# A change to a kernel

A Trainium2 kernel in Tile for eight cores. Each change is traced through the code before it is run; then its result is given, and at the end why.

## The inputs

From the reference program:

~~~python
kernel_name = 'mk_conv_preact_d2_conv_nchw256_d268d0'
~~~

The reference program's inputs, by name, type and shape, before any split over the cores:

~~~text
x: bfloat16 [32, 256, 32, 32]
L0_conv_weight: bfloat16 [256, 256, 3, 3]
L0_conv_bias: bfloat16 [256]
L1_conv_w1: bfloat16 [64, 256]
L1_conv_bn_gamma: bfloat16 [64]
L1_conv_bn_beta: bfloat16 [64]
L1_conv_bn_mean: bfloat16 [64]
L1_conv_bn_var: bfloat16 [64]
L1_conv_w2: bfloat16 [784, 64]
L1_conv_b2: bfloat16 [784]
~~~

## The kernel

This version passes the check below.

~~~python
import numpy as np
import concourse.bass as bass
from concourse import mybir
from concourse import replica_groups as RG
from concourse.libnrt import PhysicalAddress
BF = mybir.dt.bfloat16
F16 = mybir.dt.float16
F32 = mybir.dt.float32
AF = mybir.ActivationFunctionType
ALU = mybir.AluOpType
NI = 4
HW = 1024
RB, CB = 11, 4
NW = RB * CB
PS = 24
Q = 126
def input_shard_spec():
    return {"x": (("core_a", "core_b", "hbm"), None, None, None)}
def kernel(tc, ins, outs):
    nc = tc.nc
    out = outs[0]
    x = ins["x"]
    gmat = np.zeros((128, 128), np.float32)
    for c in range(128):
        gmat[c, (c // 8) * 8:(c // 8) * 8 + 8] = 1.0 / 8.0
    par = (np.arange(128) // 16) % 2
    const = np.concatenate([gmat, (par == 0)[:, None], (par == 1)[:, None], np.eye(128)], axis=1).astype(np.float32)
    const_d = nc.inline_tensor(const)
    with tc.tile_pool(name="land", bufs=1, space=bass.MemoryType.DRAM) as dpool, \
            tc.sbuf_pool(name="persist", bufs=1) as pp, \
            tc.sbuf_pool(name="work", bufs=2) as wk, \
            tc.psum_pool(name="ps_mm", bufs=2) as ps_mm, \
            tc.psum_pool(name="ps_x", bufs=1) as ps_x, \
            tc.psum_pool(name="ps_gen", bufs=4) as ps_gen, \
            tc.psum_pool(name="ps_c", bufs=1) as ps_c:
        land = [dpool.tile([8, 256, HW], BF, name=f"land{i}") for i in range(NI)]
        xt = [pp.tile([128, 2, HW], BF, name=f"x{i}") for i in range(NI)]
        with tc.collective(replica_groups=[list(range(8))], shared_outs=[l[:] for l in land], sems=NI) as cc:
            cst = pp.tile([128, 258], F32, name="cst")
            nc.sync.dma_start(out=xt[0][:], in_=x[0].rearrange("(h c) y w -> c h (y w)", h=2))
            nc.scalar.dma_start(out=cst[:], in_=const_d[:])
            wraw = [pp.tile([128, 2304], BF, name=f"wraw{i}") for i in range(2)]
            wv = ins["L0_conv_weight"]
            for oh in range(2):
                eng = nc.scalar if oh else nc.sync
                eng.dma_start(out=wraw[oh][:], in_=wv[oh * 128:(oh + 1) * 128].rearrange("o c i j -> o (c i j)"))
            for i in range(1, NI):
                nc.sync.dma_start(out=xt[i][:], in_=x[i].rearrange("(h c) y w -> c h (y w)", h=2))
            w1raw = pp.tile([128, 256], BF, name="w1raw")
            w2raw = pp.tile([98, 8, 128], BF, name="w2raw")
            b2raw = pp.tile([16, 49], BF, name="b2raw")
            cbb = pp.tile([128, 2], BF, name="cbb")
            bnb = pp.tile([128, 4], BF, name="bnb")
            with nc.allow_non_contiguous_dma(reason="small parameter loads"):
                nc.scalar.dma_start(out=cbb[:], in_=ins["L0_conv_bias"].rearrange("(h c) -> c h", h=2))
                for d in range(2):
                    nc.scalar.dma_start(out=w1raw[64 * d:64 * d + 64, :], in_=ins["L1_conv_w1"][:, :])
                    nc.scalar.dma_start(out=w2raw[:, :, 64 * d:64 * d + 64],
                                        in_=ins["L1_conv_w2"].rearrange("(t r) o -> r t o", r=98))
                    for n, nm in enumerate(("bn_gamma", "bn_beta", "bn_mean", "bn_var")):
                        nc.scalar.dma_start(out=bnb[64 * d:64 * d + 64, n:n + 1],
                                            in_=ins["L1_conv_" + nm].rearrange("(c o) -> c o", o=1))
                nc.scalar.dma_start(out=b2raw[:], in_=ins["L1_conv_b2"].rearrange("(g k) -> g k", g=16))
            gm = cst[:, 0:128]
            m0, m1 = cst[:, 128:129], cst[:, 129:130]
            eps = pp.tile([128, 1], F32, name="eps")
            nc.vector.memset(eps[:], 1e-5)
            warm = pp.tile([128, 1], F32, name="warm")
            nc.scalar.activation(warm[:], eps[:], AF.Sqrt)
            ident = pp.tile([128, 128], BF, name="ident")
            nc.vector.tensor_copy(ident[:], cst[:, 130:258])
            cbias = pp.tile([128, 2], F32, name="cbias")
            nc.vector.tensor_copy(cbias[:], cbb[:])
            apad = [pp.tile([128, 2, 34, 34], F16, name=f"apad{i}") for i in range(2)]
            zpad = [pp.tile([128, 2, CB, 39, 14], BF, name=f"zpad{i}") for i in range(2)]
            yt = [pp.tile([128, CB, 33, 8], BF, name=f"yt{i}") for i in range(2)]
            for t in apad:
                nc.gpsimd.memset(t[:], 0.0)
            for t in zpad:
                nc.gpsimd.memset(t[:], 0.0)
            for t in yt:
                nc.gpsimd.memset(t[:, :, 32, :], 0.0)
            wp = pp.tile([128, 16, 168], BF, name="wp")
            nc.gpsimd.memset(wp[:], 0.0)
            bp = pp.tile([16, 168], BF, name="bp")
            nc.gpsimd.memset(bp[:], 0.0)
            def stats(src, tag):
                st = wk.tile([128, 2, 2, 6], F32, name="st" + tag)
                mv = wk.tile([128, 2, 2], F32, name="mv" + tag)
                for h in range(2):
                    for k in range(2):
                        nc.vector.bn_stats(st[:, h, k, :], src[:, h, 512 * k:512 * k + 512])
                    nc.vector.bn_aggr(mv[:, h, :], st[:, h, :, :])
                sq = wk.tile([128, 2], F32, name="sq" + tag)
                nc.vector.tensor_tensor(sq[:], mv[:, :, 0], mv[:, :, 0], ALU.mult)
                nc.vector.tensor_tensor(mv[:, :, 1], mv[:, :, 1], sq[:], ALU.add)
                ps = ps_mm.tile([128, 512], F32, name="mm")
                nc.tensor.matmul(ps[:, 0:4], gm, mv[:].rearrange("p h s -> p (h s)"), start=True, stop=True)
                gv = wk.tile([128, 2, 2], F32, name="gv" + tag)
                nc.vector.tensor_copy(gv[:].rearrange("p h s -> p (h s)"), ps[:, 0:4])
                sc = wk.tile([128, 2, 2], F32, name="sc" + tag)
                nc.vector.tensor_tensor(sq[:], gv[:, :, 0], gv[:, :, 0], ALU.mult)
                nc.vector.tensor_tensor(sq[:], gv[:, :, 1], sq[:], ALU.subtract)
                nc.vector.tensor_scalar(sq[:], sq[:], 0.0, None, ALU.max)
                nc.scalar.activation(sq[:], sq[:], AF.Sqrt, bias=eps[:, 0:1])
                nc.vector.reciprocal(sc[:, :, 0], sq[:])
                nc.vector.scalar_tensor_tensor(sc[:, :, 1], gv[:, :, 0], -1.0, sc[:, :, 0], ALU.mult, ALU.mult)
                return sc
            wT = pp.tile([128, 2, 9, 256], F16, name="wT")
            def prep_conv_w():
                for ch in range(2):
                    for t0 in range(0, 9, 4):
                        n = min(4, 9 - t0)
                        ps = ps_gen.tile([128, 4, 256], BF, name="gen")
                        for t in range(n):
                            for oh in range(2):
                                src = wraw[oh][:].rearrange("o (c t) -> o c t", t=9)[:, ch * 128:ch * 128 + 128, t0 + t]
                                nc.tensor.transpose(ps[:, t, oh * 128:oh * 128 + 128], src, ident[:])
                        nc.vector.tensor_scalar(wT[:, ch, t0:t0 + n, :], ps[:, 0:n, :], 65504.0, -65504.0, ALU.min, ALU.max)
            w1T = pp.tile([128, 2, 128], BF, name="w1T")
            bnsc = pp.tile([128, 2], F32, name="bnsc")
            ab = pp.tile([Q, 16, PS], BF, name="ab")
            def prep_involution():
                ps = ps_gen.tile([128, 4, 256], BF, name="gen")
                for h in range(2):
                    nc.tensor.transpose(ps[:, 0, h * 128:h * 128 + 128], w1raw[:, h * 128:h * 128 + 128], ident[:])
                nc.vector.tensor_copy(w1T[:].rearrange("p h o -> p (h o)"), ps[:, 0, :])
                ps = ps_gen.tile([128, 1024], BF, name="gen")
                for t in range(8):
                    nc.tensor.transpose(ps[:, 98 * t:98 * t + 98], w2raw[:, t, :], ident[0:98, 0:98])
                nc.vector.tensor_copy(wp[:].rearrange("p g (a b) -> p g a b", b=14)[:, :, 2:9, 7:14], ps[:, 0:784].rearrange("p (g i j) -> p g i j", g=16, i=7))
                nc.vector.tensor_copy(bp[:].rearrange("p (a b) -> p a b", b=14)[:, 2:9, 7:14], b2raw[:].rearrange("g (i j) -> g i j", i=7))
                ps = ps_gen.tile([128, 512], F32, name="gen")
                for r in range(3):
                    for s in range(8):
                        nc.tensor.matmul(ps[0:Q, (r * 8 + s) * 16:(r * 8 + s) * 16 + 16],
                                         bp[:, 14 * (2 - r) + 7 - s:14 * (2 - r) + 7 - s + Q], ident[0:16, 0:16], start=True, stop=True)
                nc.vector.tensor_copy(ab[:].rearrange("p g s -> p s g"), ps[0:Q, 0:384].rearrange("p (s g) -> p s g", g=16))
                bnf = pp.tile([128, 4], F32, name="bnf")
                nc.vector.tensor_copy(bnf[:], bnb[:])
                sd = pp.tile([128, 2], F32, name="sd")
                nc.scalar.activation(sd[:, 0:1], bnf[:, 3:4], AF.Sqrt, bias=eps[:, 0:1])
                nc.vector.reciprocal(sd[:, 1:2], sd[:, 0:1])
                nc.vector.tensor_tensor(bnsc[:, 0:1], bnf[:, 0:1], sd[:, 1:2], ALU.mult)
                nc.vector.tensor_tensor(sd[:, 0:1], bnf[:, 2:3], bnsc[:, 0:1], ALU.mult)
                nc.vector.tensor_tensor(bnsc[:, 1:2], bnf[:, 1:2], sd[:, 0:1], ALU.subtract)
            def pre_stage(i):
                X = xt[i]
                sc = stats(X, "a")
                for h in range(2):
                    nc.scalar.activation(apad[i % 2][:, h, 1:33, 1:33], X[:, h, :].rearrange("p (y w) -> p y w", y=32),
                                         AF.Identity, bias=sc[:, h, 1:2], scale=sc[:, h, 0:1])
            def conv_steps(i, oh):
                X = xt[i]
                ap = apad[i % 2]
                for rh in range(2):
                    ps = ps_mm.tile([128, 512], F32, name="mm")
                    n = 0
                    for ch in range(2):
                        for t in range(9):
                            ti, tj = t // 3, t % 3
                            nc.tensor.matmul(ps[:], wT[:, ch, t, oh * 128:oh * 128 + 128],
                                             ap[:, ch, 16 * rh + ti:16 * rh + ti + 16, tj:tj + 32],
                                             start=(n == 0), stop=(n == 17))
                            n += 1
                            if n % 3 == 0 and n < 18:
                                yield
                    q = wk.tile([128, 512], F16, name="q")
                    nc.vector.tensor_scalar(q[:], ps[:], 65504.0, -65504.0, ALU.min, ALU.max)
                    xs = X[:, oh, 512 * rh:512 * rh + 512]
                    nc.vector.scalar_tensor_tensor(xs, q[:], cbias[:, oh:oh + 1], xs, ALU.add, ALU.add)
                    yield
            def gen_steps(i, h, A, xw):
                X = xt[i]
                zp = zpad[i % 2]
                y = yt[i % 2]
                if h == 0:
                    sc = stats(X, "b")
                    for hh in range(2):
                        xr = X[:, hh, :].rearrange("p (y w) -> p y w", y=32)
                        for cb in range(CB):
                            lo, hi = max(0, 8 * cb - 3), min(32, 8 * cb + 11)
                            o = zp[:, hh, cb, 3:35, lo - 8 * cb + 3:hi - 8 * cb + 3]
                            nc.vector.tensor_scalar(o, xr[:, :, lo:hi], sc[:, hh, 0:1], sc[:, hh, 1:2], ALU.mult, ALU.add)
                    for rh in range(2):
                        ps = ps_mm.tile([128, 512], F32, name="mm")
                        for hh in range(2):
                            nc.tensor.matmul(ps[:], w1T[:, hh, :], zp[:, hh, :, 3 + 16 * rh:19 + 16 * rh, 3:11],
                                             start=(hh == 0), stop=(hh == 1))
                        nc.scalar.activation(y[:, :, 16 * rh:16 * rh + 16, :], ps[:].rearrange("p (c y w) -> p c y w", c=CB, y=16),
                                             AF.Relu, bias=bnsc[:, 1:2], scale=bnsc[:, 0:1])
                    yield
                for bp2 in range(2):
                    px = ps_x.tile([128, 2, CB, 128], BF, name="px")
                    for u in range(2):
                        blk = 2 * bp2 + u
                        for cb in range(CB):
                            nc.tensor.transpose(px[0:Q, u, cb, :], zp[:, h, cb, 9 * blk:9 * blk + 9, :].rearrange("p a b -> p (a b)"), ident[:])
                    nc.vector.tensor_copy(xw[0:Q, 0, 2 * bp2:2 * bp2 + 2], px[0:Q])
                    yield
                nc.sync.dma_start(out=xw[0:84, 1, 0:4], in_=xw[42:126, 0, 0:4])
                nc.sync.dma_start(out=xw[84:126, 1, 0:3], in_=xw[0:42, 0, 1:4])
                nc.sync.dma_start(out=xw[0:42, 2, 0:3], in_=xw[84:126, 0, 0:3])
                nc.sync.dma_start(out=xw[42:126, 2, 0:3], in_=xw[0:84, 0, 1:4])
                yv = y[:].rearrange("o cb (rb r) s -> o r s rb cb", r=3)
                Af = A[:].rearrange("q g s w -> q (g s) w")
                chunks = [(k, min(11, 192 - k)) for k in range(0, 192, 11)]
                for c0 in range(0, len(chunks), 2):
                    pair = chunks[c0:c0 + 2]
                    tiles = [ps_gen.tile([128, 11, NW], F32, name="gen") for _ in pair]
                    for j in range(11):
                        for u, (k0, n) in enumerate(pair):
                            if j >= n:
                                continue
                            g, s = divmod(k0 + j, PS)
                            r, s = divmod(s, 8)
                            lo = 64 * u
                            nc.tensor.matmul(tiles[u][0:Q, j, :],
                                             wp[lo:lo + 64, 8 * h + g, 14 * (2 - r) + 7 - s:14 * (2 - r) + 7 - s + Q],
                                             yv[lo:lo + 64, r, s, :, :], start=True, stop=True)
                    for u, (k0, n) in enumerate(pair):
                        if i == NI - 1 and u == 1:
                            nc.vector.tensor_copy(Af[:, k0:k0 + n, :], tiles[u][0:Q, 0:n, :])
                        else:
                            nc.scalar.copy(Af[:, k0:k0 + n, :], tiles[u][0:Q, 0:n, :])
                    yield
            def con_steps(i, h, A, xw):
                X = xt[i]
                for r0 in range(0, RB, 2):
                    nr = min(2, RB - r0)
                    pc = ps_c.tile([128, 2, 6, 32], F32, name="pc")
                    for rb in range(r0, r0 + nr):
                        for cb in range(CB):
                            w = rb * CB + cb
                            for t in range(4):
                                o = pc[32 * t:32 * t + 32, :, 3 * (rb - r0):3 * (rb - r0) + 3, 8 * cb:8 * cb + 8]
                                l = xw[0:Q, rb % 3, rb // 3, cb, 32 * t:32 * t + 32]
                                nc.tensor.matmul(o, l, ab[:, 8 * h + 2 * t:8 * h + 2 * t + 2, :], start=True, stop=False,
                                                 tile_position=(0, 32 * t))
                            for t in range(4):
                                o = pc[32 * t:32 * t + 32, :, 3 * (rb - r0):3 * (rb - r0) + 3, 8 * cb:8 * cb + 8]
                                l = xw[0:Q, rb % 3, rb // 3, cb, 32 * t:32 * t + 32]
                                nc.tensor.matmul(o, l, A[:, 2 * t:2 * t + 2, :, w], start=False, stop=True,
                                                 tile_position=(0, 32 * t))
                    rows = min(6, 32 - 3 * r0)
                    tt = wk.tile([128, 192], F32, name="tt", bufs=3)
                    xs = X[:, h, 96 * r0:96 * r0 + 32 * rows]
                    nc.vector.scalar_tensor_tensor(tt[:, 0:32 * rows], pc[:, 0, 0:rows, :].rearrange("p r c -> p (r c)"), m0, xs, ALU.mult, ALU.add)
                    nc.vector.scalar_tensor_tensor(xs, pc[:, 1, 0:rows, :].rearrange("p r c -> p (r c)"), m1, tt[:, 0:32 * rows], ALU.mult, ALU.add)
                    yield
            def merge(*streams):
                live = [[g, n, 0] for g, n in streams if g is not None]
                while live:
                    live.sort(key=lambda e: (e[2] + 0.5) / e[1])
                    e = live[0]
                    if next(e[0], StopIteration) is StopIteration:
                        live.remove(e)
                    else:
                        e[2] += 1
            def run(f, *a):
                f(*a)
                return
                yield
            xw = [pp.tile([128, 3, 4, CB, 128], BF, name=f"xw{k}") for k in range(2)]
            for k in range(2):
                nc.gpsimd.memset(xw[k][64:128, 1, 3], 0.0)
            pre_stage(0)
            prep_conv_w()
            merge((conv_steps(0, 0), 12))
            prep_involution()
            pre_stage(1)
            merge((conv_steps(0, 1), 12))
            prev = None
            for i in range(NI):
                for h in range(2):
                    A = wk.tile([Q, 8, PS, NW], BF, name="A", bufs=3)
                    nxt = conv_steps(i + 1, h) if i + 1 < NI else None
                    pre = run(pre_stage, i + 2) if (h == 1 and i + 2 < NI) else None
                    con = con_steps(*prev) if prev else None
                    merge((gen_steps(i, h, A, xw[h]), 12), (con, 6), (nxt, 12), (pre, 1))
                    prev = (i, h, A, xw[h])
            merge((con_steps(*prev), 6))
            for arm in tc.SwitchCoreId([mybir.EngineType.Pool], n=128):
                r = arm.logical % 8
                base = arm.logical - r
                p0 = RG.logical_to_physical_core_id(base, 0)
                pa = PhysicalAddress.from_phys(p0, node_id=0)
                if r != 0:
                    mask = RG.get_dma_mask_from_physical(arm.pa.phys, p0)
                    for i in range(NI):
                        cc.remote_dma(land[i][r].rearrange("(h p) x -> p h x", h=2), xt[i][:],
                                      remote_sem=cc.sems[i], pid=pa.pnc, routing_id=pa.rid, dma_engine_mask=mask)
                else:
                    cc.wait_entry_barrier(synchronizes=[l[:] for l in land])
                    tot = sum(bin(RG.get_dma_mask_from_physical(RG.logical_to_physical_core_id(base + c, 0), p0)).count("1")
                              for c in range(1, 8))
                    ov = out.rearrange("(r i) c y w -> i r c (y w)", i=NI)
                    for i in range(NI):
                        nc.gpsimd.dma_start(ov[i, 0].rearrange("(h p) x -> p h x", h=2), xt[i][:])
                        cc.wait_inc(cc.sems[i], tot, acquire=[land[i][:]])
                        nc.gpsimd.dma_start(ov[i, 1:8], land[i][1:8])
~~~

## The check

Each version is built for the chip and then run in the instruction-level simulator with its race detector on. The run must end, and the outputs must be finite and agree with the reference within bounds. A version can fail by a data race, a semaphore race, a deadlock, NaN or inf, wrong values, a read of memory that it has not written, or a refusal by the build. The simulator fills memory that was never written with NaN and refuses most reads of bytes that still belong to an earlier tile. Tile gives a tile its slot at its first write; tiles of one tag take their slots in the order in which the code first writes them, while other ready work may be reordered; a deadlock over slots is found when the kernel is built.

## Change 1, to the kernel above

~~~diff
--- before.py
+++ after.py
@@ -2,6 +2,7 @@
 import concourse.bass as bass
 from concourse import mybir
 from concourse import replica_groups as RG
+from concourse.dve_ops import TENSOR_ADD_SAT
 from concourse.libnrt import PhysicalAddress
 BF = mybir.dt.bfloat16
 F16 = mybir.dt.float16
@@ -14,8 +15,18 @@
 NW = RB * CB
 PS = 24
 Q = 126
+FMAX = 65504.0
 def input_shard_spec():
     return {"x": (("core_a", "core_b", "hbm"), None, None, None)}
+def merge(*streams):
+    live = [[g, n, 0] for g, n in streams if g is not None]
+    while live:
+        live.sort(key=lambda e: (e[2] + 0.5) / e[1])
+        e = live[0]
+        if next(e[0], StopIteration) is StopIteration:
+            live.remove(e)
+        else:
+            e[2] += 1
 def kernel(tc, ins, outs):
     nc = tc.nc
     out = outs[0]
@@ -29,62 +40,72 @@
     with tc.tile_pool(name="land", bufs=1, space=bass.MemoryType.DRAM) as dpool, \
             tc.sbuf_pool(name="persist", bufs=1) as pp, \
             tc.sbuf_pool(name="work", bufs=2) as wk, \
-            tc.psum_pool(name="ps_mm", bufs=2) as ps_mm, \
-            tc.psum_pool(name="ps_x", bufs=1) as ps_x, \
+            tc.psum_pool(name="ps_cv", bufs=2) as ps_cv, \
             tc.psum_pool(name="ps_gen", bufs=4) as ps_gen, \
             tc.psum_pool(name="ps_c", bufs=1) as ps_c:
         land = [dpool.tile([8, 256, HW], BF, name=f"land{i}") for i in range(NI)]
         xt = [pp.tile([128, 2, HW], BF, name=f"x{i}") for i in range(NI)]
-        with tc.collective(replica_groups=[list(range(8))], shared_outs=[l[:] for l in land], sems=NI) as cc:
+        with tc.collective(replica_groups=[list(range(8))], shared_outs=[l[:] for l in land], sems=NI + 1) as cc:
+            def xload(i):
+                nc.sync.dma_start(out=xt[i][:], in_=x[i].rearrange("(h c) y w -> c h (y w)", h=2))
             cst = pp.tile([128, 258], F32, name="cst")
-            nc.sync.dma_start(out=xt[0][:], in_=x[0].rearrange("(h c) y w -> c h (y w)", h=2))
+            wpool_cm = tc.sbuf_pool(name="wload", bufs=1)
+            wpool = wpool_cm.__enter__()
+            wraw = [wpool.tile([128, 2304], BF, name=f"wraw{i}") for i in range(2)]
+            wq = [wpool.tile([128, 2304], F16, name=f"wq{i}") for i in range(2)]
+            wv = ins["L0_conv_weight"]
+            xload(0)
             nc.scalar.dma_start(out=cst[:], in_=const_d[:])
-            wraw = [pp.tile([128, 2304], BF, name=f"wraw{i}") for i in range(2)]
-            wv = ins["L0_conv_weight"]
             for oh in range(2):
-                eng = nc.scalar if oh else nc.sync
-                eng.dma_start(out=wraw[oh][:], in_=wv[oh * 128:(oh + 1) * 128].rearrange("o c i j -> o (c i j)"))
+                nc.sync.dma_start(out=wraw[oh][:], in_=wv[oh * 128:(oh + 1) * 128].rearrange("o c i j -> o (c i j)"))
             for i in range(1, NI):
-                nc.sync.dma_start(out=xt[i][:], in_=x[i].rearrange("(h c) y w -> c h (y w)", h=2))
+                xload(i)
             w1raw = pp.tile([128, 256], BF, name="w1raw")
             w2raw = pp.tile([98, 8, 128], BF, name="w2raw")
             b2raw = pp.tile([16, 49], BF, name="b2raw")
             cbb = pp.tile([128, 2], BF, name="cbb")
             bnb = pp.tile([128, 4], BF, name="bnb")
+            ae = [pp.tile([128, 2, 34, 2, 17], F16, name=f"ae{i}") for i in range(2)]
+            V = [pp.tile([128, 2, 4, 34, 16], F16, name=f"V{i}") for i in range(2)]
+            zpad = [pp.tile([128, 2, CB, 39, 14], BF, name=f"zpad{i}") for i in range(2)]
+            yt = [pp.tile([128, CB, 33, 8], BF, name=f"yt{i}") for i in range(2)]
+            wp = pp.tile([128, 16, 168], BF, name="wp")
+            bp = pp.tile([16, 168], BF, name="bp")
+            xw = [pp.tile([128, 3, 4, CB, 128], BF, name=f"xw{k}") for k in range(2)]
+            nc.gpsimd.memset(ae[0][:], 0.0)
             with nc.allow_non_contiguous_dma(reason="small parameter loads"):
-                nc.scalar.dma_start(out=cbb[:], in_=ins["L0_conv_bias"].rearrange("(h c) -> c h", h=2))
+                nc.gpsimd.dma_start(out=cbb[:], in_=ins["L0_conv_bias"].rearrange("(h c) -> c h", h=2))
                 for d in range(2):
-                    nc.scalar.dma_start(out=w1raw[64 * d:64 * d + 64, :], in_=ins["L1_conv_w1"][:, :])
-                    nc.scalar.dma_start(out=w2raw[:, :, 64 * d:64 * d + 64],
+                    nc.gpsimd.dma_start(out=w1raw[64 * d:64 * d + 64, :], in_=ins["L1_conv_w1"][:, :])
+                    nc.gpsimd.dma_start(out=w2raw[:, :, 64 * d:64 * d + 64],
                                         in_=ins["L1_conv_w2"].rearrange("(t r) o -> r t o", r=98))
                     for n, nm in enumerate(("bn_gamma", "bn_beta", "bn_mean", "bn_var")):
-                        nc.scalar.dma_start(out=bnb[64 * d:64 * d + 64, n:n + 1],
+                        nc.gpsimd.dma_start(out=bnb[64 * d:64 * d + 64, n:n + 1],
                                             in_=ins["L1_conv_" + nm].rearrange("(c o) -> c o", o=1))
-                nc.scalar.dma_start(out=b2raw[:], in_=ins["L1_conv_b2"].rearrange("(g k) -> g k", g=16))
+                nc.gpsimd.dma_start(out=b2raw[:], in_=ins["L1_conv_b2"].rearrange("(g k) -> g k", g=16))
+            nc.gpsimd.memset(wp[:], 0.0)
+            nc.gpsimd.memset(bp[:], 0.0)
+            nc.gpsimd.memset(ae[1][:], 0.0)
+            for k in range(2):
+                nc.gpsimd.memset(zpad[k][:], 0.0)
+                nc.gpsimd.memset(yt[k][:, :, 32, :], 0.0)
+                nc.gpsimd.memset(xw[k][64:128, 1, 3], 0.0)
             gm = cst[:, 0:128]
             m0, m1 = cst[:, 128:129], cst[:, 129:130]
-            eps = pp.tile([128, 1], F32, name="eps")
-            nc.vector.memset(eps[:], 1e-5)
+            idf = cst[:, 130:258]
+            eps = pp.tile([128, 2], F32, name="eps")
+            nc.vector.memset(eps[:, 0:1], 1e-5)
+            nc.vector.memset(eps[:, 1:2], 0.25e-5)
             warm = pp.tile([128, 1], F32, name="warm")
-            nc.scalar.activation(warm[:], eps[:], AF.Sqrt)
+            nc.scalar.activation(warm[:], eps[:, 0:1], AF.Sqrt)
             ident = pp.tile([128, 128], BF, name="ident")
-            nc.vector.tensor_copy(ident[:], cst[:, 130:258])
+            nc.vector.tensor_copy(ident[:], idf)
+            idq = {}
+            for v in (0.5, 0.25, -0.25):
+                idq[v] = pp.tile([128, 128], F16, name=f"idq{len(idq)}")
+                nc.vector.tensor_scalar(idq[v][:], idf, v, None, ALU.mult)
             cbias = pp.tile([128, 2], F32, name="cbias")
-            nc.vector.tensor_copy(cbias[:], cbb[:])
-            apad = [pp.tile([128, 2, 34, 34], F16, name=f"apad{i}") for i in range(2)]
-            zpad = [pp.tile([128, 2, CB, 39, 14], BF, name=f"zpad{i}") for i in range(2)]
-            yt = [pp.tile([128, CB, 33, 8], BF, name=f"yt{i}") for i in range(2)]
-            for t in apad:
-                nc.gpsimd.memset(t[:], 0.0)
-            for t in zpad:
-                nc.gpsimd.memset(t[:], 0.0)
-            for t in yt:
-                nc.gpsimd.memset(t[:, :, 32, :], 0.0)
-            wp = pp.tile([128, 16, 168], BF, name="wp")
-            nc.gpsimd.memset(wp[:], 0.0)
-            bp = pp.tile([16, 168], BF, name="bp")
-            nc.gpsimd.memset(bp[:], 0.0)
-            def stats(src, tag):
+            def stats(src, tag, var_scale, eps_col):
                 st = wk.tile([128, 2, 2, 6], F32, name="st" + tag)
                 mv = wk.tile([128, 2, 2], F32, name="mv" + tag)
                 for h in range(2):
@@ -94,7 +115,7 @@
                 sq = wk.tile([128, 2], F32, name="sq" + tag)
                 nc.vector.tensor_tensor(sq[:], mv[:, :, 0], mv[:, :, 0], ALU.mult)
                 nc.vector.tensor_tensor(mv[:, :, 1], mv[:, :, 1], sq[:], ALU.add)
-                ps = ps_mm.tile([128, 512], F32, name="mm")
+                ps = ps_gen.tile([128, 512], F32, name="gen")
                 nc.tensor.matmul(ps[:, 0:4], gm, mv[:].rearrange("p h s -> p (h s)"), start=True, stop=True)
                 gv = wk.tile([128, 2, 2], F32, name="gv" + tag)
                 nc.vector.tensor_copy(gv[:].rearrange("p h s -> p (h s)"), ps[:, 0:4])
@@ -102,21 +123,31 @@
                 nc.vector.tensor_tensor(sq[:], gv[:, :, 0], gv[:, :, 0], ALU.mult)
                 nc.vector.tensor_tensor(sq[:], gv[:, :, 1], sq[:], ALU.subtract)
                 nc.vector.tensor_scalar(sq[:], sq[:], 0.0, None, ALU.max)
-                nc.scalar.activation(sq[:], sq[:], AF.Sqrt, bias=eps[:, 0:1])
+                nc.scalar.activation(sq[:], sq[:], AF.Sqrt, bias=eps[:, eps_col:eps_col + 1], scale=var_scale)
                 nc.vector.reciprocal(sc[:, :, 0], sq[:])
                 nc.vector.scalar_tensor_tensor(sc[:, :, 1], gv[:, :, 0], -1.0, sc[:, :, 0], ALU.mult, ALU.mult)
                 return sc
-            wT = pp.tile([128, 2, 9, 256], F16, name="wT")
+            U = pp.tile([128, 2, 4, 3, 256], F16, name="U")
+            TAPS = (((0, 0.5),), ((0, 0.25), (1, 0.25), (2, 0.25)), ((0, 0.25), (1, -0.25), (2, 0.25)), ((2, 0.5),))
             def prep_conv_w():
-                for ch in range(2):
-                    for t0 in range(0, 9, 4):
-                        n = min(4, 9 - t0)
-                        ps = ps_gen.tile([128, 4, 256], BF, name="gen")
-                        for t in range(n):
-                            for oh in range(2):
-                                src = wraw[oh][:].rearrange("o (c t) -> o c t", t=9)[:, ch * 128:ch * 128 + 128, t0 + t]
-                                nc.tensor.transpose(ps[:, t, oh * 128:oh * 128 + 128], src, ident[:])
-                        nc.vector.tensor_scalar(wT[:, ch, t0:t0 + n, :], ps[:, 0:n, :], 65504.0, -65504.0, ALU.min, ALU.max)
+                for oh in range(2):
+                    nc.vector.tensor_scalar(wq[oh][:], wraw[oh][:], FMAX, -FMAX, ALU.min, ALU.max)
+                combos = [(ch, k, i) for ch in range(2) for k in range(4) for i in range(3)]
+                Uf = U[:].rearrange("p a b c o -> p (a b c) o")
+                for n0 in range(0, 24, 2):
+                    ps = ps_gen.tile([128, 2, 256], F32, name="gen")
+                    for u in range(2):
+                        ch, k, i = combos[n0 + u]
+                        for oh in range(2):
+                            wvw = wq[oh][:].rearrange("o (c t) -> o c t", t=9)
+                            for m, (j, v) in enumerate(TAPS[k]):
+                                nc.tensor.matmul(ps[:, u, oh * 128:oh * 128 + 128],
+                                                 wvw[:, ch * 128:ch * 128 + 128, 3 * i + j], idq[v][:],
+                                                 start=(m == 0), stop=(m == len(TAPS[k]) - 1))
+                    if (n0 // 2) % 2:
+                        nc.vector.tensor_copy(Uf[:, n0:n0 + 2, :], ps[:])
+                    else:
+                        nc.scalar.copy(Uf[:, n0:n0 + 2, :], ps[:])
             w1T = pp.tile([128, 2, 128], BF, name="w1T")
             bnsc = pp.tile([128, 2], F32, name="bnsc")
             ab = pp.tile([Q, 16, PS], BF, name="ab")
@@ -128,13 +159,16 @@
                 ps = ps_gen.tile([128, 1024], BF, name="gen")
                 for t in range(8):
                     nc.tensor.transpose(ps[:, 98 * t:98 * t + 98], w2raw[:, t, :], ident[0:98, 0:98])
-                nc.vector.tensor_copy(wp[:].rearrange("p g (a b) -> p g a b", b=14)[:, :, 2:9, 7:14], ps[:, 0:784].rearrange("p (g i j) -> p g i j", g=16, i=7))
-                nc.vector.tensor_copy(bp[:].rearrange("p (a b) -> p a b", b=14)[:, 2:9, 7:14], b2raw[:].rearrange("g (i j) -> g i j", i=7))
+                nc.vector.tensor_copy(wp[:].rearrange("p g (a b) -> p g a b", b=14)[:, :, 2:9, 7:14],
+                                      ps[:, 0:784].rearrange("p (g i j) -> p g i j", g=16, i=7))
+                nc.vector.tensor_copy(bp[:].rearrange("p (a b) -> p a b", b=14)[:, 2:9, 7:14],
+                                      b2raw[:].rearrange("g (i j) -> g i j", i=7))
                 ps = ps_gen.tile([128, 512], F32, name="gen")
                 for r in range(3):
                     for s in range(8):
+                        off = 14 * (2 - r) + 7 - s
                         nc.tensor.matmul(ps[0:Q, (r * 8 + s) * 16:(r * 8 + s) * 16 + 16],
-                                         bp[:, 14 * (2 - r) + 7 - s:14 * (2 - r) + 7 - s + Q], ident[0:16, 0:16], start=True, stop=True)
+                                         bp[:, off:off + Q], ident[0:16, 0:16], start=True, stop=True)
                 nc.vector.tensor_copy(ab[:].rearrange("p g s -> p s g"), ps[0:Q, 0:384].rearrange("p (s g) -> p s g", g=16))
                 bnf = pp.tile([128, 4], F32, name="bnf")
                 nc.vector.tensor_copy(bnf[:], bnb[:])
@@ -144,68 +178,100 @@
                 nc.vector.tensor_tensor(bnsc[:, 0:1], bnf[:, 0:1], sd[:, 1:2], ALU.mult)
                 nc.vector.tensor_tensor(sd[:, 0:1], bnf[:, 2:3], bnsc[:, 0:1], ALU.mult)
                 nc.vector.tensor_tensor(bnsc[:, 1:2], bnf[:, 1:2], sd[:, 0:1], ALU.subtract)
-            def pre_stage(i):
+            xbs = {}
+            def pre_steps(i):
                 X = xt[i]
-                sc = stats(X, "a")
+                e = ae[i % 2]
+                sc = stats(X, "a", 0.25, 1)
+                yield
                 for h in range(2):
-                    nc.scalar.activation(apad[i % 2][:, h, 1:33, 1:33], X[:, h, :].rearrange("p (y w) -> p y w", y=32),
-                                         AF.Identity, bias=sc[:, h, 1:2], scale=sc[:, h, 0:1])
+                    xr = X[:, h, :].rearrange("p (y w e) -> p y w e", y=32, e=2)
+                    for par_ in range(2):
+                        o = e[:, h, 1:33, 1 - par_, par_:par_ + 16]
+                        nc.scalar.activation(o, xr[:, :, :, par_], AF.Identity, bias=sc[:, h, 1:2], scale=sc[:, h, 0:1])
+                yield
+                E0, E1 = e[:, :, :, 0, 0:16], e[:, :, :, 0, 1:17]
+                O0, O1 = e[:, :, :, 1, 0:16], e[:, :, :, 1, 1:17]
+                for k, (a, b, op) in enumerate(((E0, E1, ALU.subtract), (O0, E1, ALU.add), (E1, O0, ALU.subtract), (O1, O0, ALU.subtract))):
+                    eng = nc.vector if (i == 0 or k < 2) else nc.gpsimd
+                    eng.tensor_tensor(V[i % 2][:, :, k], a, b, op)
+                xb = wk.tile([128, 2, HW], F32, name="xb")
+                xbs[i] = xb
+                for h in range(2):
+                    nc.vector.tensor_scalar(xb[:, h, :], X[:, h, :], cbias[:, h:h + 1], None, ALU.add)
+                yield
             def conv_steps(i, oh):
                 X = xt[i]
-                ap = apad[i % 2]
+                v = V[i % 2]
                 for rh in range(2):
-                    ps = ps_mm.tile([128, 512], F32, name="mm")
-                    n = 0
-                    for ch in range(2):
-                        for t in range(9):
-                            ti, tj = t // 3, t % 3
-                            nc.tensor.matmul(ps[:], wT[:, ch, t, oh * 128:oh * 128 + 128],
-                                             ap[:, ch, 16 * rh + ti:16 * rh + ti + 16, tj:tj + 32],
-                                             start=(n == 0), stop=(n == 17))
-                            n += 1
-                            if n % 3 == 0 and n < 18:
-                                yield
-                    q = wk.tile([128, 512], F16, name="q")
-                    nc.vector.tensor_scalar(q[:], ps[:], 65504.0, -65504.0, ALU.min, ALU.max)
-                    xs = X[:, oh, 512 * rh:512 * rh + 512]
-                    nc.vector.scalar_tensor_tensor(xs, q[:], cbias[:, oh:oh + 1], xs, ALU.add, ALU.add)
+                    bank = [ps_cv.tile([128, 2, 256], F32, name="cv") for _ in range(2)]
+                    for k in range(4):
+                        n = 0
+                        for ch in range(2):
+                            for ti in range(3):
+                                nc.tensor.matmul(bank[k // 2][:, k % 2, :], U[:, ch, k, ti, oh * 128:oh * 128 + 128],
+                                                 v[:, ch, k, 16 * rh + ti:16 * rh + ti + 16, :],
+                                                 start=(n == 0), stop=(n == 5))
+                                n += 1
+                        if k < 3:
+                            yield
+                    c1 = wk.tile([128, 256], F32, name="c1")
+                    t = wk.tile([128, 256], F32, name="t")
+                    u = wk.tile([128, 256], F32, name="u")
+                    q = wk.tile([128, 16, 16, 2], F16, name="q")
+                    nc.scalar.copy(c1[:], bank[0][:, 1, :])
+                    nc.vector.tensor_tensor(t[:], bank[0][:, 0, :], c1[:], ALU.add)
+                    nc.vector.tensor_tensor(u[:], c1[:], bank[1][:, 0, :], ALU.subtract)
+                    w16 = lambda a: a.rearrange("p (a b) -> p a b", a=16)
+                    nc.vector.custom_op(TENSOR_ADD_SAT, out=q[:, :, :, 0], in0=w16(t[:]), in1=w16(bank[1][:, 0, :]), s0=FMAX, s1=-FMAX)
+                    nc.vector.custom_op(TENSOR_ADD_SAT, out=q[:, :, :, 1], in0=w16(u[:]), in1=w16(bank[1][:, 1, :]), s0=FMAX, s1=-FMAX)
+                    sl = slice(512 * rh, 512 * rh + 512)
+                    nc.gpsimd.tensor_tensor(X[:, oh, sl], q[:].rearrange("p a b c -> p (a b c)"), xbs[i][:, oh, sl], ALU.add)
                     yield
-            def gen_steps(i, h, A, xw):
+            def mid_steps(i):
                 X = xt[i]
                 zp = zpad[i % 2]
                 y = yt[i % 2]
-                if h == 0:
-                    sc = stats(X, "b")
+                sc = stats(X, "b", 1.0, 0)
+                yield
+                for hh in range(2):
+                    xr = X[:, hh, :].rearrange("p (y w) -> p y w", y=32)
+                    for cb in range(CB):
+                        lo, hi = max(0, 8 * cb - 3), min(32, 8 * cb + 11)
+                        o = zp[:, hh, cb, 3:35, lo - 8 * cb + 3:hi - 8 * cb + 3]
+                        eng = nc.gpsimd if (hh == 1 and i > 0) else nc.vector
+                        eng.tensor_scalar(o, xr[:, :, lo:hi], sc[:, hh, 0:1], sc[:, hh, 1:2], ALU.mult, ALU.add)
+                yield
+                for rh in range(2):
+                    ps = ps_gen.tile([128, 512], F32, name="gen")
                     for hh in range(2):
-                        xr = X[:, hh, :].rearrange("p (y w) -> p y w", y=32)
-                        for cb in range(CB):
-                            lo, hi = max(0, 8 * cb - 3), min(32, 8 * cb + 11)
-                            o = zp[:, hh, cb, 3:35, lo - 8 * cb + 3:hi - 8 * cb + 3]
-                            nc.vector.tensor_scalar(o, xr[:, :, lo:hi], sc[:, hh, 0:1], sc[:, hh, 1:2], ALU.mult, ALU.add)
-                    for rh in range(2):
-                        ps = ps_mm.tile([128, 512], F32, name="mm")
-                        for hh in range(2):
-                            nc.tensor.matmul(ps[:], w1T[:, hh, :], zp[:, hh, :, 3 + 16 * rh:19 + 16 * rh, 3:11],
-                                             start=(hh == 0), stop=(hh == 1))
-                        nc.scalar.activation(y[:, :, 16 * rh:16 * rh + 16, :], ps[:].rearrange("p (c y w) -> p c y w", c=CB, y=16),
-                                             AF.Relu, bias=bnsc[:, 1:2], scale=bnsc[:, 0:1])
-                    yield
+                        nc.tensor.matmul(ps[:], w1T[:, hh, :], zp[:, hh, :, 3 + 16 * rh:19 + 16 * rh, 3:11],
+                                         start=(hh == 0), stop=(hh == 1))
+                    nc.scalar.activation(y[:, :, 16 * rh:16 * rh + 16, :], ps[:].rearrange("p (c y w) -> p c y w", c=CB, y=16),
+                                         AF.Relu, bias=bnsc[:, 1:2], scale=bnsc[:, 0:1])
+                yield
+            def win_steps(i, h, xwt):
+                zp = zpad[i % 2]
                 for bp2 in range(2):
-                    px = ps_x.tile([128, 2, CB, 128], BF, name="px")
+                    px = ps_gen.tile([128, 2, CB, 128], BF, name="gen")
                     for u in range(2):
                         blk = 2 * bp2 + u
                         for cb in range(CB):
                             nc.tensor.transpose(px[0:Q, u, cb, :], zp[:, h, cb, 9 * blk:9 * blk + 9, :].rearrange("p a b -> p (a b)"), ident[:])
-                    nc.vector.tensor_copy(xw[0:Q, 0, 2 * bp2:2 * bp2 + 2], px[0:Q])
+                    nc.vector.tensor_copy(xwt[0:Q, 0, 2 * bp2:2 * bp2 + 2], px[0:Q])
                     yield
-                nc.sync.dma_start(out=xw[0:84, 1, 0:4], in_=xw[42:126, 0, 0:4])
-                nc.sync.dma_start(out=xw[84:126, 1, 0:3], in_=xw[0:42, 0, 1:4])
-                nc.sync.dma_start(out=xw[0:42, 2, 0:3], in_=xw[84:126, 0, 0:3])
-                nc.sync.dma_start(out=xw[42:126, 2, 0:3], in_=xw[0:84, 0, 1:4])
+                nc.sync.dma_start(out=xwt[0:84, 1, 0:4], in_=xwt[42:126, 0, 0:4])
+                nc.sync.dma_start(out=xwt[84:126, 1, 0:3], in_=xwt[0:42, 0, 1:4])
+                nc.sync.dma_start(out=xwt[0:42, 2, 0:3], in_=xwt[84:126, 0, 0:3])
+                nc.sync.dma_start(out=xwt[42:126, 2, 0:3], in_=xwt[0:84, 0, 1:4])
+            def gen_steps(i, h, A, xwt):
+                y = yt[i % 2]
                 yv = y[:].rearrange("o cb (rb r) s -> o r s rb cb", r=3)
                 Af = A[:].rearrange("q g s w -> q (g s) w")
                 chunks = [(k, min(11, 192 - k)) for k in range(0, 192, 11)]
                 for c0 in range(0, len(chunks), 2):
+                    if c0 == 4:
+                        yield from win_steps(i, h, xwt)
                     pair = chunks[c0:c0 + 2]
                     tiles = [ps_gen.tile([128, 11, NW], F32, name="gen") for _ in pair]
                     for j in range(11):
@@ -215,87 +281,99 @@
                             g, s = divmod(k0 + j, PS)
                             r, s = divmod(s, 8)
                             lo = 64 * u
-                            nc.tensor.matmul(tiles[u][0:Q, j, :],
-                                             wp[lo:lo + 64, 8 * h + g, 14 * (2 - r) + 7 - s:14 * (2 - r) + 7 - s + Q],
+                            off = 14 * (2 - r) + 7 - s
+                            nc.tensor.matmul(tiles[u][:, j, :], wp[lo:lo + 64, 8 * h + g, off:off + 128],
                                              yv[lo:lo + 64, r, s, :, :], start=True, stop=True)
                     for u, (k0, n) in enumerate(pair):
                         if i == NI - 1 and u == 1:
                             nc.vector.tensor_copy(Af[:, k0:k0 + n, :], tiles[u][0:Q, 0:n, :])
                         else:
                             nc.scalar.copy(Af[:, k0:k0 + n, :], tiles[u][0:Q, 0:n, :])
-                    yield
-            def con_steps(i, h, A, xw):
+                    if (c0 // 2) % 2:
+                        yield
+                yield
+            def con_steps(i, h, A, xwt):
                 X = xt[i]
-                for r0 in range(0, RB, 2):
-                    nr = min(2, RB - r0)
-                    pc = ps_c.tile([128, 2, 6, 32], F32, name="pc")
-                    for rb in range(r0, r0 + nr):
+                for r0 in range(0, RB, 4):
+                    rbs = range(r0, min(r0 + 4, RB))
+                    pc = ps_c.tile([128, 2, 2, 8, 32], F32, name="pc")
+                    for rb in rbs:
+                        b, rr = divmod(rb - r0, 2)
                         for cb in range(CB):
                             w = rb * CB + cb
-                            for t in range(4):
-                                o = pc[32 * t:32 * t + 32, :, 3 * (rb - r0):3 * (rb - r0) + 3, 8 * cb:8 * cb + 8]
-                                l = xw[0:Q, rb % 3, rb // 3, cb, 32 * t:32 * t + 32]
+                            ops = [(pc[32 * t:32 * t + 32, b, :, 3 * rr:3 * rr + 3, 8 * cb:8 * cb + 8],
+                                    xwt[0:Q, rb % 3, rb // 3, cb, 32 * t:32 * t + 32]) for t in range(4)]
+                            for t, (o, l) in enumerate(ops):
                                 nc.tensor.matmul(o, l, ab[:, 8 * h + 2 * t:8 * h + 2 * t + 2, :], start=True, stop=False,
                                                  tile_position=(0, 32 * t))
-                            for t in range(4):
-                                o = pc[32 * t:32 * t + 32, :, 3 * (rb - r0):3 * (rb - r0) + 3, 8 * cb:8 * cb + 8]
-                                l = xw[0:Q, rb % 3, rb // 3, cb, 32 * t:32 * t + 32]
+                            for t, (o, l) in enumerate(ops):
                                 nc.tensor.matmul(o, l, A[:, 2 * t:2 * t + 2, :, w], start=False, stop=True,
                                                  tile_position=(0, 32 * t))
-                    rows = min(6, 32 - 3 * r0)
-                    tt = wk.tile([128, 192], F32, name="tt", bufs=3)
-                    xs = X[:, h, 96 * r0:96 * r0 + 32 * rows]
-                    nc.vector.scalar_tensor_tensor(tt[:, 0:32 * rows], pc[:, 0, 0:rows, :].rearrange("p r c -> p (r c)"), m0, xs, ALU.mult, ALU.add)
-                    nc.vector.scalar_tensor_tensor(xs, pc[:, 1, 0:rows, :].rearrange("p r c -> p (r c)"), m1, tt[:, 0:32 * rows], ALU.mult, ALU.add)
+                    tt = wk.tile([128, 2, 192], F32, name="tt")
+                    pv = [pc[:, :, g2, 0:6, :].rearrange("p b r c -> p b (r c)") for g2 in range(2)]
+                    if r0 + 4 <= RB:
+                        pieces = [(slice(0, 2), 192, 96 * r0)]
+                    else:
+                        pieces = [(slice(0, 1), 192, 96 * r0), (slice(1, 2), 64, 96 * r0 + 192)]
+                    for bs, n, px0 in pieces:
+                        nb = bs.stop - bs.start
+                        xs = X[:, h, px0:px0 + nb * n].rearrange("p (b n) -> p b n", b=nb)
+                        nc.vector.scalar_tensor_tensor(tt[:, bs, 0:n], pv[0][:, bs, 0:n], m0, xs, ALU.mult, ALU.add)
+                        nc.vector.scalar_tensor_tensor(xs, pv[1][:, bs, 0:n], m1, tt[:, bs, 0:n], ALU.mult, ALU.add)
                     yield
-            def merge(*streams):
-                live = [[g, n, 0] for g, n in streams if g is not None]
-                while live:
-                    live.sort(key=lambda e: (e[2] + 0.5) / e[1])
-                    e = live[0]
-                    if next(e[0], StopIteration) is StopIteration:
-                        live.remove(e)
+            ov = out.rearrange("(r i) c y w -> i r c (y w)", i=NI)
+            def exchange(sends, collects):
+                for arm in tc.SwitchCoreId([mybir.EngineType.Pool], n=128):
+                    r = arm.logical % 8
+                    base = arm.logical - r
+                    phys = [RG.logical_to_physical_core_id(base + c, 0) for c in range(8)]
+                    pa = PhysicalAddress.from_phys(phys[0], node_id=0)
+                    if r != 0:
+                        mask = RG.get_dma_mask_from_physical(arm.pa.phys, phys[0])
+                        for i, h, s in sends:
+                            if h is None:
+                                dst, src = land[i][r].rearrange("(h p) x -> p h x", h=2), xt[i][:]
+                            else:
+                                dst, src = land[i][r, 128 * h:128 * h + 128, :], xt[i][:, h, :]
+                            cc.remote_dma(dst, src, remote_sem=cc.sems[s], pid=pa.pnc, routing_id=pa.rid, dma_engine_mask=mask)
                     else:
-                        e[2] += 1
-            def run(f, *a):
-                f(*a)
-                return
-                yield
-            xw = [pp.tile([128, 3, 4, CB, 128], BF, name=f"xw{k}") for k in range(2)]
-            for k in range(2):
-                nc.gpsimd.memset(xw[k][64:128, 1, 3], 0.0)
-            pre_stage(0)
+                        cc.wait_entry_barrier(synchronizes=[l[:] for l in land])
+                        tot = sum(bin(RG.get_dma_mask_from_physical(phys[c], phys[0])).count("1") for c in range(1, 8))
+                        for i, h, s in sends:
+                            if h is None:
+                                nc.gpsimd.dma_start(ov[i, 0].rearrange("(h p) x -> p h x", h=2), xt[i][:])
+                            else:
+                                nc.gpsimd.dma_start(ov[i, 0, 128 * h:128 * h + 128], xt[i][:, h, :])
+                        for i, h, s in collects:
+                            cs = slice(0, 256) if h is None else slice(128 * h, 128 * h + 128)
+                            cc.wait_inc(cc.sems[s], tot, acquire=[land[i][:, cs]])
+                            nc.gpsimd.dma_start(ov[i, 1:8, cs], land[i][1:8, cs])
+            merge((pre_steps(0), 3))
             prep_conv_w()
-            merge((conv_steps(0, 0), 12))
+            wpool_cm.__exit__(None, None, None)
+            apool_cm = tc.sbuf_pool(name="abuf", bufs=3, reuse_waits="tile")
+            apool = apool_cm.__enter__()
+            nc.vector.tensor_copy(cbias[:], cbb[:])
+            merge((conv_steps(0, 0), 8))
             prep_involution()
-            pre_stage(1)
-            merge((conv_steps(0, 1), 12))
+            merge((conv_steps(0, 1), 8), (pre_steps(1), 3))
+            merge((conv_steps(1, 0), 8), (mid_steps(0), 3))
             prev = None
-            for i in range(NI):
-                for h in range(2):
-                    A = wk.tile([Q, 8, PS, NW], BF, name="A", bufs=3)
-                    nxt = conv_steps(i + 1, h) if i + 1 < NI else None
-                    pre = run(pre_stage, i + 2) if (h == 1 and i + 2 < NI) else None
-                    con = con_steps(*prev) if prev else None
-                    merge((gen_steps(i, h, A, xw[h]), 12), (con, 6), (nxt, 12), (pre, 1))
-                    prev = (i, h, A, xw[h])
-            merge((con_steps(*prev), 6))
-            for arm in tc.SwitchCoreId([mybir.EngineType.Pool], n=128):
-                r = arm.logical % 8
-                base = arm.logical - r
-                p0 = RG.logical_to_physical_core_id(base, 0)
-                pa = PhysicalAddress.from_phys(p0, node_id=0)
-                if r != 0:
-                    mask = RG.get_dma_mask_from_physical(arm.pa.phys, p0)
-                    for i in range(NI):
-                        cc.remote_dma(land[i][r].rearrange("(h p) x -> p h x", h=2), xt[i][:],
-                                      remote_sem=cc.sems[i], pid=pa.pnc, routing_id=pa.rid, dma_engine_mask=mask)
-                else:
-                    cc.wait_entry_barrier(synchronizes=[l[:] for l in land])
-                    tot = sum(bin(RG.get_dma_mask_from_physical(RG.logical_to_physical_core_id(base + c, 0), p0)).count("1")
-                              for c in range(1, 8))
-                    ov = out.rearrange("(r i) c y w -> i r c (y w)", i=NI)
-                    for i in range(NI):
-                        nc.gpsimd.dma_start(ov[i, 0].rearrange("(h p) x -> p h x", h=2), xt[i][:])
-                        cc.wait_inc(cc.sems[i], tot, acquire=[land[i][:]])
-                        nc.gpsimd.dma_start(ov[i, 1:8], land[i][1:8])
+            for s in range(2 * NI):
+                i, h = divmod(s, 2)
+                A = apool.tile([Q, 8, PS, NW], BF, name="A")
+                unit = s + 3
+                cv = conv_steps(*divmod(unit, 2)) if unit < 2 * NI else None
+                pre = pre_steps(unit // 2 + 1) if (unit % 2 == 1 and unit // 2 + 1 < NI) else None
+                mid = mid_steps(i + 1) if (h == 1 and i + 1 < NI) else None
+                con = con_steps(*prev) if prev else None
+                merge((gen_steps(i, h, A, xw[h]), 7), (con, 3), (cv, 8), (pre, 3), (mid, 3))
+                if prev and prev[1] == 1:
+                    j = prev[0]
+                    exchange([(j, None, j)], [(j - 1, None, j - 1)] if j else [])
+                prev = (i, h, A, xw[h])
+                if s == 2 * NI - 1:
+                    exchange([(NI - 1, 0, NI - 1)], [(NI - 2, None, NI - 2)])
+            merge((con_steps(*prev), 3))
+            exchange([(NI - 1, 1, NI)], [(NI - 1, 0, NI - 1), (NI - 1, 1, NI)])
+            apool_cm.__exit__(None, None, None)
~~~

### Trace

1. Hunks in diff order.
 - `merge` moves to module level and `FMAX` appears.
 - Pools: `ps_mm` and `ps_x` go; `ps_cv` (bufs 2) arrives. Collective semaphores become NI + 1.
 - A `wload` pool holds `wraw` and `wq`. It is later closed and followed by `abuf`.
 - Parameter loads move to the gpsimd queue and the memsets move up.
 - `eps` gains a second column and `idq` scaled identities appear. The line that fills `cbias` leaves the setup section.
 - `stats` takes a scale and an epsilon column, with PSUM tag `gen`.
 - `U`, `pre_steps` and `conv_steps` use four products per pair of output columns instead of nine taps. `xb` (F32, tag `xb`, bufs 2) holds X plus bias.
 - `mid_steps` and `win_steps` are split out of `gen_steps`, and the weight operand widens to 128 columns.
 - `pc` grows to [128,2,2,8,32], and the final adds are regrouped.
 - `exchange` is called several times, and the driver order is new.

2. PSUM space. `cv` tiles are 2·256·4 = 2048 bytes, so two banks. `gen` tiles are at most 2 KiB ([128,1024] BF, [128,2,256] F32, 11·44·4 = 1936), so four banks. `pc` is 2·2·8·32·4 = 4096 bytes, two banks. Total 8 of 8: it fits.

3. SBUF space. The persistent tiles sum to about 113 KB: xt 16384, ae 9248, V 17408, zpad 17472, yt 4224, wp 5376, xw 24576, U 12288 and smaller ones. Work is about 28 KB, with xb 16384 of it. `abuf` is 3·8·24·44·2 = 50688. The sum is near 192 KB, against about 208 KiB usable, with `wload` (18432) closed before `abuf` opens. There is room.

4. Accumulation bits. Could two groups in one bank spoil each other? In `conv_steps`, k=0 runs its six matmuls with `stop=(n == 5)` before k=1 starts in the same bank. The PSUM page of the Trainium skill says `first_mm` clears the bits over the bank and written quadrants but leaves data, so the finished k=0 half keeps its values. In `con_steps` the four start matmuls go to four quadrants, and the four accumulating ones follow before the next `cb`. In `prep_conv_w` each (u, oh) chain ends before the next begins. No group is cut.

5. Column transform. Even x columns go to odd padded columns (`1 - par_` = 1, offset 0), and odd x columns to even padded index w+1. Then V0 = d0−d2, V1 = d1+d2, V2 = d2−d1, V3 = d3−d1. The taps 0.5, 0.25, ±0.25, 0.5 are halved, offset by the factor two from `stats(X, "a", 0.25, 1)` with 0.25e-5. The outputs are m0+m1+m2 and m1−m2+m3, the right pair given V3's sign. `TENSOR_ADD_SAT`'s body is not printed; from its name and operands it adds and clamps. Each vector operation there has one PSUM input, since `c1` was copied to SBUF, and gpsimd sees only `q`, `xb` and X.

6. Widened slice in `gen_steps`: the largest `off` is 14·2+7−0 = 35, so 35+128 = 163, below 168. The copies read rows 0:Q only. In bounds.

7. Last `con_steps` trip: r0 = 8, rb 8, 9, 10. Block 0 has six rows; block 1 holds rr = 0 only. The pieces read 192 columns of block 0 and 64 of block 1, both written. The pixel end is 768+192+64 = 1024. Correct.

8. Buffer turnover in the driver. At s=0, unit 3 is conv (1,1) and pre is 2, writing V[0] after conv (0,1) in an earlier merge. At s=1, conv (2,0) and mid(1), after conv (1,1). At s=3, conv (3,0) and mid(2), rewriting zpad[0] after gen (0,1) at s=1. At s=5, mid(3) after conv (3,1) at s=4. `xw[h]` is rewritten at s+2, after its contraction at s+1. No PSUM `gen` tile stays unread over a yield, so no slot cycle appears.

9. First reads of the new `xb`. Who writes `cbias` before `pre_steps(0)` reads it? The read is `nc.vector.tensor_scalar(xb[:, h, :], X[:, h, :], cbias[:, h:h + 1], None, ALU.add)`, in the part after the second yield. The call `merge((pre_steps(0), 3))` has one stream and loops `while live` until StopIteration, so all three parts are traced in that call, this read included.

10. The only writer now is `nc.vector.tensor_copy(cbias[:], cbb[:])`, printed after `merge((pre_steps(0), 3))`, `prep_conv_w()` and the opening of `apool`. The earlier copy right after `cbias = pp.tile(...)` is deleted. No memset touches `cbias`, and `bufs=1` with a name of its own gives no earlier holder.

11. Could scheduling put the write first? Dependencies come from traced order: the read precedes the write, so the copy becomes a write after a read and must stay behind it. In the old code `cbias` was read only in `conv_steps`, after the copy; moving the bias addition into `pre_steps` changed that. Thus for image 0 the read takes place on a tile that has no first write, and hence no slot or defined contents. Images 1 to 3 come after the copy and are fine.

12. Consequence if run on: `xb` of image 0 holds NaN and reaches X through the gpsimd addition, then the group statistics and the output. The uninitialised read itself comes earlier than any bad output. Whether it is reported at tracing or in simulation is not shown by the printed lines, but it is the same read.

13. Remaining: `exchange`. Images 0 to 2 use semaphores 0 to 2 whole; the last image uses 3 for half 0 and 4 for half 1, so NI + 1 suffices. Each semaphore is waited on once with the same total. Half 0 of image 3 is sent after con (3,0) in the s=7 merge. Sound on the printed lines.

14. Weighing: the single firm fault is the read of `cbias` ahead of its only write, present on every schedule and met in the first stage. The version is expected to fail as a read of never-written memory. NaN in the outputs, or a build-time report of the same read, are lesser alternatives.

Verdict before the run: it reads memory that it has not written, or goes out of bounds (chance of passing: 4 in 100).

### Result

The version read memory that it had not written, or went out of bounds.

~~~text
concourse.bass_interp.WorkerFailure: Worker process crashed during simulation: 1 (exit code 1), 2 (exit code 1), 3 (exit code 1), 4 (exit code 1), 5 (exit code 1), 6 (exit code 1), 7 (exit code 1), 8 (exit code 1)
Worker 1 raised RuntimeError: Attempt to read data for sbuf tensor cbias_192 (id: 38) accessed memory that's uninitialized
(The other workers' errors are in this exception's `raised`, and on stderr.)
~~~

## Trying a fix

Steps 9 to 11 found it: the uninitialized tensor `cbias_192` (id 38), named in Worker 1's error, is `cbias`, read for `xb` in `pre_steps(0)`. The repair puts its only write before `merge((pre_steps(0), 3))`; beside its tile line, every reader follows it.

~~~diff
--- before.py
+++ after.py
@@ -106,4 +106,5 @@
                 nc.vector.tensor_scalar(idq[v][:], idf, v, None, ALU.mult)
             cbias = pp.tile([128, 2], F32, name="cbias")
+            nc.vector.tensor_copy(cbias[:], cbb[:])
             def stats(src, tag, var_scale, eps_col):
                 st = wk.tile([128, 2, 2, 6], F32, name="st" + tag)
@@ -354,5 +355,4 @@
             apool_cm = tc.sbuf_pool(name="abuf", bufs=3, reuse_waits="tile")
             apool = apool_cm.__enter__()
-            nc.vector.tensor_copy(cbias[:], cbb[:])
             merge((conv_steps(0, 0), 8))
             prep_involution()
~~~

The copy now precedes every read of `cbias`, and the load of `cbb` is already traced above it, so both dependencies are ordinary reads after writes. No tile or byte is added and no wait can form a cycle. The remaining risk is a second fault hidden by the early stop, above all in the repeated `exchange` calls, the reuse of the `wload` space or the custom operation. The printed turnover looks sound, so passing is likely. Chance of passing: 80 in 100.

The patched version passed the check.

The pass confirms that the early write of `cbias` removes the uninitialized read, and that no other fault of the change stops the simulated check; the patched version was not run on a chip. The patch cures the fault and keeps the whole change, giving up only the late place of the copy. Directly before `merge((pre_steps(0), 3))` would also do. The two hunks were run together, so neither is proven alone.

## Why change 1 failed

The deciding rule, that a version can fail by a read of memory that it has not written, comes from the stated check. Before the change the copy stood straight after the tile's creation, ahead of every read.

The values on a chip would not be safe either (not run): `xb` of image 0 would be X plus whatever bytes `cbias` held, and the gpsimd addition carries that into `xt[0]`, its statistics and the output.

The trace in hindsight. The trace's verdict was right. Steps 9 and 10 decided it, and both hold.

One false phrase: step 11's "on a tile that has no first write"; the tile does have one, the late copy, but it follows the reads. The "no slot" drawn from it does not hold either: the version was built, and the simulator reports a read of the tile's uninitialized memory. The conclusion stands.

Step 1's count "four products per pair of output columns instead of nine taps" is loose: per input channel, the code runs four products for each of three kernel rows, twelve per pair of output columns, where the old code ran nine taps at each of the two columns, eighteen. Nothing rested on it. Step 5 rested on a guess about the unprinted body of `TENSOR_ADD_SAT`. Step 12 left open where the read is reported; the message settles that as the simulation. The patched version's pass supports steps 2 to 8 and 13 in the simulator, where the remaining lines are the same.

To carry over. When a change moves a read of a tile earlier or a write of it later, find the writes of the bytes that are read and check that the code issues them before the first read.
